# A change to a kernel

A Trainium2 kernel in raw Bass. Each change is traced through the code before it is run; then its result is given, and at the end why.

## The inputs

From the reference program:

~~~python
kernel_name = 'mk_vit_tower_cls_d1_tok_img768_r4_5fd9f2'
~~~

The reference program's inputs, by name, type and shape:

~~~text
x: float32 [64, 3, 96, 96]
cls_tok: float32 [1, 1, 192]
L0_tok_ln_gamma: float32 [3840]
L0_tok_ln_beta: float32 [3840]
L0_tok_W: float32 [3840, 192]
L0_tok_b: float32 [192]
L0_attn_W: float32 [1, 192, 576]
L0_ffn_g1: float32 [192]
L0_ffn_b1: float32 [192]
L0_ffn_g2: float32 [192]
L0_ffn_b2: float32 [192]
L0_ffn_Wr: float32 [192]
L0_ffn_br: float32 []
L0_ffn_Wq: float32 [192, 192]
L0_ffn_bq: float32 [192]
L0_ffn_Wk: float32 [192, 192]
L0_ffn_bk: float32 [192]
L0_ffn_Wv: float32 [192, 192]
L0_ffn_bv: float32 [192]
L0_ffn_Wo: float32 [192, 192]
L0_ffn_bo: float32 [192]
L0_ffn_Wm: float32 [192, 192]
L0_ffn_bm: float32 [192]
L0_ffn_W1: float32 [192, 768]
L0_ffn_bf1: float32 [768]
L0_ffn_W2: float32 [768, 192]
L0_ffn_bf2: float32 [192]
~~~

## The kernel

This version passes the check below. Parts that the changes do not touch are left out, as marked.

~~~python
from contextlib import ExitStack
import concourse.bass as bass
from concourse import mybir
F32 = mybir.dt.float32
BF16 = mybir.dt.bfloat16
ALU = mybir.AluOpType
ACT = mybir.ActivationFunctionType
AX_X = mybir.AxisListType.X
B, C, HW = 64, 3, 96
PS = 16
NP = HW // PS
POS = NP * NP + 1
D = 192
DH2 = D // 2
SH = 5
FEAT = PS * PS * SH * C
HEADS, DH = 12, 16
HH = HEADS // 2
F = 768
FC = F // 128
TOPK = max(1, int(round(0.15 * POS)))
EPS = 1e-5
IB = 16
ITERS = B // IB
UNITS = 2
GI = 3
GROUPS = 3
SLOTS = GI * GROUPS
GT = GI * POS
UT = SLOTS * POS
UR = [min(UT, IB * POS - u * UT) for u in range(UNITS)]
SEL = GI * TOPK
USEL = SEL * GROUPS
HS = HH * SEL
XP = NP * IB
ROWS = PS + 2
MAIN = C * PS * PS
EDGE = 2 * C * PS
WIN = MAIN + 2 * EDGE
KW = MAIN // 128
CH = KW + 2
WCOL = D + 2
CHUNK = [128] * KW + [EDGE, EDGE + 1]
PER = 24
GS = PER // (UNITS * GROUPS)
US = PER // UNITS
TJOBS = 16
TS_ = PER // (TJOBS // 2)
UP = US // FC
TURN = """
    sums.0 patch.3 halo.0 copy.0 copy.1 token.0 patch.4 copy.2 copy.3 patch.5 up.0 norm1.0 copy.4 copy.5
    sums.1 up.1 flip1.0 up.2 token.1 uv.0 up.3 norm1.1 flip1.1 score.0 uv.1 score.1 up.4
    weigh.0 up.5 up.6 weigh.1 attend.0 up.7 attend.1 up.8 squares.0
    norm2.0 up.9 up.10 norm2.1 squares.1 flip2.0 up.11 flip2.1 squares.2
    project.0 down.0 project.1 squares.3 router.0 down.1 router.1 squares.4
    rank.0 down.2 rank.1 squares.5 pool.0 down.3 pool.1 down.4
    pick.0 down.5 pick.1 turn.0 turn.1 query.0 turn.2 turn.3 query.1 turn.4 turn.5
    logits.0 turn.6 turn.7 logits.1 turn.8 turn.9 shares.0 turn.10 turn.11 shares.1 turn.12 turn.13
    flip3.0 turn.14 turn.15 flip3.1 context.0 patch.0 context.1 out.0 patch.1 out.1
    scatter.0 patch.2 scatter.1 norm3.0 norm3.1 flip4.0 flip4.1
"""
def plan(before, after):
    order = []
    for item in TURN.split():
        name, k = item.split(".")
        k = int(k)
        if name in ("up", "down"):
            wanted = before
        elif name in ("halo", "copy", "squares", "turn") or (name == "patch" and k < GROUPS):
            wanted = after
        else:
            wanted = True
        if wanted:
            order.append((name, k))
    return order
def prologue():
    order = [("halo", 0)] + [("copy", n) for n in range(NP)] + [("attn", 0), ("qk", 0)]
    for n in range(NP):
        order += ([("shift", n)] if n < SH else []) + [("squares", n)]
    for j in range(CH):
        order += [("turn", 2 * j), ("turn", 2 * j + 1), ("window", j)]
    return order + [("colsum", 0), ("patch", 0), ("rows", 0), ("patch", 1), ("bias", 0), ("patch", 2), ("ready", 0)]
AFTER_LAST = [("up", n) for n in range(UNITS * FC)] + [("down", n) for n in range(UNITS * GROUPS)]
DIAG = 128 + PS
BAND = DIAG + PS * PS
EROW = (C - 1 + C) * PS
ECOL = (2 * C - 1) * PS + PS // 2
ZC = 2 * D + 2
NEG = -1e30
def vit_tower(nc, A, out):
    x_d, cls_d = A["x"], A["cls_tok"]
    with ExitStack() as ctx:
        def sb(name, shape, dt=F32):
            return ctx.enter_context(nc.sbuf_tensor(name, shape, dt))
        def sem(name):
            return ctx.enter_context(nc.semaphore(name))
        ps = ctx.enter_context(nc.psum_tensor("ps", [128, 8, 512], F32))
        ident = sb("ident", [128, 128])
        ones = sb("ones", [128, 128])
        same = sb("same", [GT, GI, POS])
        before = sb("before", [GT, GI, POS])
        same_sel = sb("same_sel", [GT, GI, TOPK])
        slot_no = sb("slot_no", [GT, GI, TOPK])
        head_mask = sb("head_mask", [DH2, HH, SEL])
        img_of_tok = sb("img_of_tok", [GI, GI, POS], BF16)
# ... lines 106 to 145 left out
        def per_unit(name, shape):
            return [sb(f"{name}{u}", shape) for u in range(UNITS)]
# ... lines 148 to 161 left out
        uT = [shareT[u][0:DH2] for u in range(UNITS)]
        pick = per_unit("pick", [GT, GROUPS, USEL])
        pickT = per_unit("pickT", [USEL, UT])
        zselT = per_unit("zselT", [DH2 + 1, 2, USEL])
# ... lines 166 to 175 left out
        s = {n: sem(n) for n in (
# ... lines 177 to 179 left out
            "colsum_mm colsum_ev token_bias rows_mm bias_mm weights_ready "
            "main_copied edge_copied cnt_ready cnt_used sq_ready tr_a tr_d ev_a ev_d tok_mm m_mu m_sq m_var m_veps "
            "rp_ready m_nmr t1_done h_done bn1 bn1_agg v1_ready r1_ready raw_ev e_done eT_mm eT_a eT_d u_mm u_ev v_mm v_ev s_mm s_max "
            "s_nb at_exp at_sum o_mm h2_done bn2 bn2_agg v2_ready v2b_ready r2_ready z_done hid_done zT_mm zT_a zT_d p_mm p_ev "
            "k_mm k_ev sg_exp sg_add score rank_mm rk1 rk2 rk3 pick_done not_sel sy_done pool_mm al1 al2 al3 mix1 mix2 mix3 "
            "pT_ev zs_mm zs_ev q_mm qb_done l_mm l_max l_nb l_exp l_rcp pr_done prT_mm prT_a prT_d c_mm ctm_done "
            "ctx_done ao_mm ao_ev x_mm hh_done bn3 bn3_agg v3_ready r3_ready z2_done z2T_mm z2T_a z2T_d base1 base2 up_mm gelu_done dn_mm fin_done"
        ).split()}
        STORED = 16 * UNITS * GROUPS
        class Tile:
            def __init__(self, eng, i):
                self.eng, self.i, self.b = eng, i, i * PER
            def wait(self, name, n):
                self.eng.wait_ge(s[name], self.b + n)
            def group(self, name, u, g):
                self.wait(name, US * u + GS * (g + 1))
            def unit(self, name, u):
                self.wait(name, US * (u + 1))
            def before(self, name, n=0):
                if self.i is not FIRST:
                    self.wait(name, -n)
        FIRST = 0
        def turns(eng, do):
            def run(i, order):
                for name, k in order:
                    if name in ("up", "down"):
                        tile = i - 1
                    elif name in ("halo", "copy", "squares", "turn") or (name == "patch" and k < GROUPS):
                        tile = i + 1
                    else:
                        tile = i
                    if name in do:
                        do[name](Tile(eng, tile), k)
            run(-1, prologue())
            run(0, plan(False, True))
            with eng.Fori(1, ITERS - 1) as i:
                run(i, plan(True, True))
            run(ITERS - 1, plan(True, False))
            run(ITERS, AFTER_LAST)
        def bank(u, k):
            return ps[:, 3 * u + k, :]
        def spare(n):
            return ps[:, 6 + n % 2, :]
        def win_src(j, half):
            return spare(half)[0:CHUNK[j], 0:3 * XP].rearrange("p (w h b) -> p b h w", w=3, h=NP)
        def win_dst(j, half):
            v = winT[0:CHUNK[j], j].rearrange("p u t -> p (u t)")[:, 0:IB * POS].rearrange("p (b q) -> p b q", q=POS)[:, :, 1:]
            return v.rearrange("p b (h w) -> p b h w", w=NP)[:, :, :, 3 * half:3 * half + 3]
        def v_bank(u, g):
            return bank(u, 1)[0:GT, g * D:(g + 1) * D] if g < 2 else bank(u, 2)[0:GT, 0:D]
        def o_bank(u, g):
            return bank(u, 0)[0:GT, g * D:(g + 1) * D] if g < 2 else bank(u, 1)[0:GT, 0:D]
        def pool_bank(u, g, n=D + 1, o=0):
            return bank(u, 0)[0:GT, g * 256 + o:g * 256 + n] if g < 2 else bank(u, 1)[0:GT, o:n]
        def x_bank(u, g):
            return bank(u, 0)[0:GT, g * 256:g * 256 + D] if g < 2 else bank(u, 1)[0:GT, 0:D]
        def real(u, g):
            return min(GT, UR[u] - GT * g)
        tok_rows = A["L0_tok_W"].rearrange("(a p f) d -> p a f d", a=2, f=SH * C)
        OFF = [0, 1, -1, PS, -PS]
# ... lines 240 to 243 left out
        def chunked(name):
            return A[name].rearrange("(c p) n -> p c n", c=2)
        def row(name):
            return A[name].rearrange("(a n) -> a n", a=1)
# ... lines 248 to 262 left out
        def _(sp):
            sp.wait_ge(s["strips_zero"], 1)
            def load_images(i):
                for y in range(NP):
                    r0, r1 = max(0, PS * y - 1), min(HW, PS * y + PS + 1)
                    o = r0 - (PS * y - 1)
                    sp.dma_start(strips[IB * y:IB * (y + 1), :, o:o + r1 - r0, :],
                                 x_d[bass.ds(i * IB, IB), :, r0:r1, :]).then_inc(s["x_in"], 16)
# ... lines 271 to 281 left out
            sp.dma_start(w2[:], A["L0_ffn_W2"].rearrange("(c p) n -> p c n", p=128)).then_inc(s["d_big"], 16)
            with sp.Fori(0, ITERS - 1) as i:
                t = Tile(sp, i)
                t.wait("main_copied", PER)
                t.wait("edge_copied", PER)
                load_images(i + 1)
            with sp.Fori(0, ITERS) as i:
                t = Tile(sp, i)
                for u in range(UNITS):
                    for g in range(GROUPS):
                        t.group("fin_done", u, g)
                        sp.dma_start(out_rows[bass.ds(i * (IB * POS) + (u * UT + g * GT), real(u, g)), :],
                                     base[u][0:real(u, g), g, :]).then_inc(s["out_done"], 16)
            sp.wait_ge(s["out_done"], ITERS * STORED)
        @block.gpsimd
        def _(pool):
            g = nc.gpsimd
            done = [0]
            def step(ins):
                done[0] += 1
                ins.then_inc(s["c_pool"], 1)
                pool.wait_ge(s["c_pool"], done[0])
            step(g.memset(strips[:, :, 0, :], 0.0))
            g.memset(strips[:, :, ROWS - 1, :], 0.0).then_inc(s["strips_zero"], 1)
            def select(view, src, pattern, base, cm, op, fill=0.0):
                step(g.affine_select(out=view, in_=src, compare_op=op, fill=fill, base=base,
                                     pattern=pattern, channel_multiplier=cm))
            def blocks(view, step_, width, n, inner):
                step(g.memset(view, 1.0))
                select(view, view, [[-step_, n], *[[0, k] for k in inner]], 0, 1, ALU.is_ge)
                select(view, view, [[step_, n], *[[0, k] for k in inner]], width - 1, -1, ALU.is_ge)
# ... lines 313 to 328 left out
            st5 = strips[:].rearrange("p c y (w x) -> p c y w x", x=PS)
            def halo(t, _):
                pool.wait_ge(s["x_in"], (t.i + 1) * (16 * NP))
                if t.i is FIRST:
                    pool.wait_ge(s["pads_zero"], 4)
                t.before("tr_a")
                t.before("tr_d")
                for a in range(2):
                    src = st5[:, :, a * (ROWS - 1), :, :].rearrange("p c w x -> p w c x")
                    g.tensor_copy(w5[:, :, 0, a, :, :], src).then_inc(s["edge_copied"], PER // 4)
                for a in range(2):
                    x0 = PS - 1 if a == 0 else PS
                    src = strips[:, :, 1:PS + 1, x0:x0 + PS * (NP - 2) + 1:PS].rearrange("p c y w -> p w c y")
                    g.tensor_copy(w5[:, 1 - a:NP - a, 1, a, :, :], src).then_inc(s["edge_copied"], PER // 4)
            def rsqrt(t, u, src, dst, name, ready):
                t.unit(name, u)
                g.tensor_tensor(dst, src, minus_half[0:GT, 0:GROUPS], ALU.pow).then_inc(s[ready], US)
            def sums(t, u):
                rsqrt(t, u, mom[u][:, 3, :], mom[u][:, 4, :], "m_veps", "rp_ready")
            def token(t, u):
                rsqrt(t, u, sc[u][:, 0, :], sc[u][:, 1, :], "v1_ready", "r1_ready")
            def attend(t, u):
                t.unit("v2_ready", u)
                t.unit("v2b_ready", u)
                g.tensor_tensor(sc[u][:, 4:6, :], sc[u][:, 2:4, :],
                                minus_half[0:GT, 0:1].broadcast_to((GT, 2 * GROUPS)).rearrange("p (a g) -> p a g", a=2),
                                ALU.pow).then_inc(s["r2_ready"], US)
            def pool_(t, u):
                t.unit("mix1", u)
                g.tensor_tensor(tmp[u][:, :, 0:D], tmp[u][:, :, 0:D], proj[u][:, :, D:2 * D], ALU.add).then_inc(s["mix2"], US)
            def shares(t, u):
                t.unit("l_rcp", u)
                g.tensor_tensor(pr[u][:], pr[u][:], lsc[u][:, 3, :].rearrange("p (x a) -> p x a", a=1)
                                .broadcast_to((HS, 2 * GROUPS, GT)), ALU.mult).then_inc(s["pr_done"], US)
            def scatter(t, u):
                rsqrt(t, u, sc[u][:, 6, :], sc[u][:, 7, :], "v3_ready", "r3_ready")
                if t.i is not FIRST:
                    pool.wait_ge(s["out_done"], t.i * STORED)
                g.tensor_tensor(base[u][:], h[u][:], hid[u][:], ALU.add).then_inc(s["base1"], US)
                t.unit("base1", u)
                g.tensor_tensor(base[u][:], base[u][:], bf2_all[:].rearrange("p (a d) -> p a d", a=1)
                                .broadcast_to((GT, GROUPS, D)), ALU.add).then_inc(s["base2"], US)
            def constants(t, _):
                for a in range(1, 1 + UNITS):
                    u = a - 1
                    step(g.memset(pick[u][:], 0.0))
                    step(g.memset(eT[u][DH2:, 0, :], 1.0))
                    step(g.memset(z2T[u][DH2:, 0, :], 1.0))
# ... lines 377 to 395 left out
                g.memset(cr[:, 1, :, 0:1], 0.0).then_inc(s["consts_done"], 1)
            turns(pool, dict(attn=constants, halo=halo, sums=sums, token=token, attend=attend, pool=pool_,
                             shares=shares, scatter=scatter))
        @block.scalar
        def _(act):
            a_ = nc.scalar
            def copy(dst, src, name, n, scale=1.0):
                a_.activation(dst, src, ACT.Copy, scale=scale).then_inc(s[name], n)
            def copy_window(t, w):
                if w == 0:
                    act.wait_ge(s["x_in"], (t.i + 1) * (16 * NP))
                    t.before("tr_a")
                    t.before("tr_d")
                copy(wins[:, w, 0:MAIN].rearrange("p (c y x) -> p c y x", c=C, y=PS),
                     strips[:, :, 1:PS + 1, PS * w:PS * (w + 1)], "main_copied", GS)
            def squares(t, w):
                if w == 0:
                    t.wait("edge_copied", PER)
                t.wait("main_copied", GS * (w + 1))
                if w > 0:
                    t.wait("cnt_used", GS * w)
                else:
                    t.before("cnt_used")
                a_.activation(wcnt[:], wins[:, w, 0:WIN], ACT.Square).then_inc(s["cnt_ready"], GS)
            def window(t, j):
                if j in (3, 7):
                    t_ = j // 2
                    act.wait_ge(s["window_mm"], j + 1)
                    n = 128 if j < KW else EDGE
                    copy(w_eff[0:n, j - 1:j + 1, 0:D], ps[0:n, t_, 0:2 * D].rearrange("p (c n) -> p c n", c=2), "window_a", 1)
            def turn(t, n):
                j, half = n // 2, n % 2
                t.wait("tr_d" if half else "tr_a", TS_ * (j + 1))
                if n == 0:
                    t.before("tok_mm")
                copy(win_dst(j, half), win_src(j, half), "ev_d" if half else "ev_a", TS_)
            def patch(t, n):
                u, g = divmod(n, GROUPS)
                t.group("tok_mm", u, g)
                if n == 0:
                    t.before("h_done")
                copy(raw[u][:, g, :], spare(n)[0:GT, 0:WCOL], "raw_ev", GS)
            def flip1(t, u):
                t.wait("eT_mm", US * u + US // 2)
                copy(eT[u][0:DH2, 0, :], bank(u, 0)[0:DH2, 0:UT], "eT_a", US)
            def uv(t, u):
                for m in range(2):
                    t.wait("u_mm", US * u + US // 2 * (m + 1))
                    copy(uT[u][:, m, :], bank(u, 2 - 2 * m)[0:DH2, 0:UT], "u_ev", US // 2)
            def score(t, u):
                t.unit("s_nb", u)
                for g in range(GROUPS):
                    a_.activation(at[u][:, g, :], bank(u, 0)[0:GT, g * GT:(g + 1) * GT], ACT.Exp, bias=sc[u][:, 9, g:g + 1],
                                  scale=D ** -0.5, accum_out=sc[u][:, 10, g:g + 1]).then_inc(s["at_exp"], GS)
            def weigh(t, u):
                t.unit("at_sum", u)
                for g in range(GROUPS):
                    t.group("v_mm", u, max(g, 1))
                    copy(vs[u][:, g, 0:D], v_bank(u, g), "v_ev", GS, sc[u][:, 11, g:g + 1])
            def flip2(t, u):
                t.wait("zT_mm", US * u + US // 2)
                copy(eT[u][0:DH2, 0, :], bank(u, 2)[0:DH2, 0:UT], "zT_a", US)
            def project(t, u):
                for g in range(GROUPS):
                    t.group("p_mm", u, g)
                    copy(proj[u][:, g, :], bank(u, g)[0:GT, 0:ZC], "p_ev", GS)
                t.unit("p_ev", u)
                a_.activation(sc[u][:, 12, :], proj[u][:, :, ZC - 1], ACT.Exp, scale=-1.0).then_inc(s["sg_exp"], US)
                for m in range(2):
                    t.wait("k_mm", US * u + US // 2 * (m + 1))
                    copy(uT[u][:, m, :], bank(u, m)[0:DH2, 0:UT], "k_ev", US // 2)
            def router(t, u):
                t.unit("score", u)
                for g in range(GROUPS):
                    copy(sy[u][:, g, :], proj[u][:, g, D:2 * D + 1], "sy_done", GS, sc[u][:, 13, g:g + 1])
            def pick_(t, u):
                t.unit("zs_mm", u)
                copy(zselT[u][0:DH2], bank(u, 2)[0:DH2, 0:128].rearrange("p (c n) -> p c n", c=2)[:, :, 0:USEL], "zs_ev", US)
                copy(pickT[u][:], bank(u, 2)[0:USEL, 128:128 + UT], "pT_ev", US)
            def logits(t, u):
                t.unit("l_nb", u)
                for k in range(2 * GROUPS):
                    c, g = k // GROUPS, k % GROUPS
                    a_.activation(pr[u][:, k, :], bank(u, c)[0:HS, g * GT:(g + 1) * GT], ACT.Exp,
                                  bias=lsc[u][:, 1, k:k + 1], scale=DH ** -0.5,
                                  accum_out=lsc[u][:, 2, k:k + 1]).then_inc(s["l_exp"], US // 6)
            def flip3(t, u):
                t.wait("prT_mm", US * u + US // 2)
                copy(prT[u][:, 0, :], bank(u, 0)[0:GT, 0:GROUPS * HS], "prT_a", US)
            def out_(t, u):
                t.unit("ao_mm", u)
                copy(ao[u][:], bank(u, 2)[0:USEL, 0:D], "ao_ev", US)
            def flip4(t, u):
                t.wait("z2T_mm", US * u + US // 2)
                copy(z2T[u][0:DH2, 0, :], bank(u, 2)[0:DH2, 0:UT], "z2T_a", US)
            def up(t, k):
                u, m = divmod(k, FC)
                t.wait("up_mm", US * u + UP * (m + 1))
                if k == 0:
                    t.before("dn_mm")
                a_.activation(gelu_t[u][:, m, :], spare(m)[:, 0:UR[u]], ACT.Gelu).then_inc(s["gelu_done"], UP)
            def ready(t, _):
                act.wait_ge(s["weights_ready"], 1)
# ... lines 499 to 501 left out
        def _(dve):
            v = nc.vector
            done = [0]
            def step(ins):
                done[0] += 1
                ins.then_inc(s["c_dve"], 1)
                dve.wait_ge(s["c_dve"], done[0])
# ... lines 509 to 534 left out
            def attn(t, _):
                for k, dst in ((0, w_qT), (1, w_kT)):
                    dve.wait_ge(s["attn_mm"], 1 + k)
                    v.tensor_copy(dst[:], ps[0:DH2, k, 0:2 * D].rearrange("p (c n) -> p c n", c=2)).then_inc(s["attn_ev"], 1)
            def qk(t, _):
                dve.wait_ge(s["qk_mm"], 1)
                v.tensor_copy(w_qk[:], ps[0:DH2, 2, 0:2 * D].rearrange("p (c n) -> p c n", c=2)).then_inc(s["qk_ev"], 1)
            def shift(t, k):
                dve.wait_ge(s["beta_mm"], k + 1)
                view = w_raw[:, :, C * k:C * (k + 1)]
                gam = gb_raw[:, 0, :, C * k:C * (k + 1)].rearrange("p a (f n) -> p a f n", n=1).broadcast_to((128, 2, C, D))
                v.tensor_tensor(view, view, gam, ALU.mult).then_inc(s["gamma_done"], 1)
            def window(t, j):
                if j in (1, 5):
                    dve.wait_ge(s["window_mm"], j + 1)
                    v.tensor_copy(w_eff[:, j - 1:j + 1, 0:D], ps[:, j // 2, 0:2 * D].rearrange("p (c n) -> p c n", c=2))\
                        .then_inc(s["window_d"], 1)
                if j == 0:
                    dve.wait_ge(s["count_mm"], 1)
                    v.tensor_copy(w_eff[:, 0:KW, D].rearrange("p (c a) -> p c a", c=C),
                                  ps[:, 4, 0:2].rearrange("p (b a) -> p b a", b=1).broadcast_to((128, C, 2))).then_inc(s["count_ev"], 1)
            def colsum_(t, _):
                dve.wait_ge(s["colsum_mm"], 1)
                v.tensor_copy(colsum[:], ps[0:GT, 5, 0:D]).then_inc(s["colsum_ev"], 1)
                dve.wait_ge(s["d_small"], 16 * len(small))
                v.tensor_tensor(rows1[:, 1, :], ps[0:1, 5, 256:256 + D], rows1[:, 1, :], ALU.add).then_inc(s["token_bias"], 1)
            def rows(t, _):
                dve.wait_ge(s["rows_mm"], 1)
                step(v.tensor_tensor(wz[DH2:, 0, 0:ZC], ps[0:1, 0, 0:ZC], wz_b[:, 0:ZC], ALU.add))
                step(v.tensor_tensor(wz[DH2:, 0, ZC:], ps[0:1, 1, 0:2 * D], wz_b[:, ZC:], ALU.add))
                for j in range(2):
                    step(v.tensor_tensor(w1[DH2:, 0, j * 384:(j + 1) * 384], ps[0:1, 2 + j, 0:384], w1_b[:, j * 384:(j + 1) * 384], ALU.add))
                for c in range(2):
                    step(v.tensor_scalar(wz[0:DH2, c, :], wz[0:DH2, c, :], gcol[:, 0, c:c + 1], None, ALU.mult))
                    step(v.tensor_scalar(w1[0:DH2, c, :], w1[0:DH2, c, :], gcol[:, 2, c:c + 1], None, ALU.mult))
            def bias(t, _):
                dve.wait_ge(s["bias_mm"], 1)
                v.tensor_copy(tok_bias[:], ps[0:GT, 4, 0:D]).then_inc(s["weights_ready"], 1)
            def ready(t, _):
                dve.wait_ge(s["weights_ready"], 1)
                dve.wait_ge(s["consts_done"], 1)
            def squares(t, w):
                t.wait("cnt_ready", GS * (w + 1))
                if t.i is FIRST and w == 0:
                    dve.wait_ge(s["counts_done"], 5)
                v.tensor_tensor_reduce(wcnt[:], wcnt[:], counts[:], 1.0, 0.0, ALU.mult, ALU.add,
                                       wins[:, w, WIN:WIN + 1]).then_inc(s["cnt_used"], GS)
            def sums(t, u):
                m = mom[u]
                t.unit("raw_ev", u)
                v.tensor_scalar(m[:, 0, :], raw[u][:, :, D], 1.0 / FEAT, None, ALU.mult).then_inc(s["m_mu"], US)
                t.unit("m_mu", u)
                v.tensor_tensor(m[:, 1, :], m[:, 0, :], m[:, 0, :], ALU.mult).then_inc(s["m_sq"], US)
                t.unit("m_sq", u)
                v.scalar_tensor_tensor(out=m[:, 2, :], in0=raw[u][:, :, D + 1], scalar=1.0 / FEAT, in1=m[:, 1, :],
                                       op0=ALU.mult, op1=ALU.subtract).then_inc(s["m_var"], US)
                t.unit("m_var", u)
                v.tensor_scalar(m[:, 3, :], m[:, 2, :], 0.0, EPS, ALU.max, ALU.add).then_inc(s["m_veps"], US)
            def stats(t, u, src, written, name, agg, outs):
                for g in range(GROUPS):
                    t.group(written, u, g)
                    v.bn_stats(bn[u][:, g, :], src[u][:, g, :]).then_inc(s[name], GS)
                t.unit(name, u)
                v.tensor_copy(mom[u][:, 1, :], bn[u][:, :, 0]).then_inc(s[agg], US // 4)
                for g in range(GROUPS):
                    v.bn_aggr(mv[u][:, g, :], bn[u][:, g, :]).then_inc(s[agg], US // 4)
                for ready, dst, fac, add in outs:
                    t.unit(agg, u)
                    v.tensor_scalar(sc[u][:, dst, :], mv[u][:, :, 1], fac, add, ALU.mult, ALU.add).then_inc(s[ready], US)
            def normalise(u, src, r, name):
                for g in range(GROUPS):
                    v.tensor_scalar(e[u][:, g, :], src[u][:, g, :], mv[u][:, g, 0:1], sc[u][:, r, g:g + 1],
                                    ALU.subtract, ALU.mult).then_inc(s[name], GS)
            def token(t, u):
                m = mom[u]
                t.unit("rp_ready", u)
# ... lines 611 to 621 left out
                stats(t, u, h, "h_done", "bn1", "bn1_agg", [("v1_ready", 0, 1.0, EPS)])
            def norm1(t, u):
                t.unit("r1_ready", u)
                normalise(u, h, 1, "e_done")
            def flip1(t, u):
                t.unit("eT_mm", u)
                v.tensor_copy(eT[u][0:DH2, 1, :], bank(u, 1)[0:DH2, 0:UT]).then_inc(s["eT_d"], US)
            def score(t, u):
                t.unit("s_mm", u)
                v.tensor_reduce(sc[u][:, 8, :], bank(u, 0)[0:GT, 0:UT].rearrange("p (g q) -> p g q", g=GROUPS), AX_X,
                                ALU.max).then_inc(s["s_max"], US)
                t.unit("s_max", u)
                v.tensor_scalar(sc[u][:, 9, :], sc[u][:, 8, :], -(D ** -0.5), None, ALU.mult).then_inc(s["s_nb"], US)
            def weigh(t, u):
                t.unit("at_exp", u)
                v.reciprocal(sc[u][:, 11, :], sc[u][:, 10, :]).then_inc(s["at_sum"], US)
            def attend(t, u):
                for g in range(GROUPS):
                    t.group("o_mm", u, max(g, 1))
                    v.tensor_tensor(h[u][:, g, :], h[u][:, g, :], o_bank(u, g), ALU.add).then_inc(s["h2_done"], GS)
                stats(t, u, h, "h2_done", "bn2", "bn2_agg",
                      [("v2_ready", 2, 1.0, EPS), ("v2b_ready", 3, 1.0 + EPS, EPS * EPS)])
            def norm2(t, u):
                t.unit("r2_ready", u)
                normalise(u, h, 5, "z_done")
            def flip2(t, u):
                t.unit("zT_mm", u)
                v.tensor_copy(eT[u][0:DH2, 1, :], bank(u, 1)[0:DH2, 0:UT]).then_inc(s["zT_d"], US)
                for g in range(GROUPS):
                    v.tensor_scalar(hid[u][:, g, :], h[u][:, g, :], mv[u][:, g, 0:1], sc[u][:, 4, g:g + 1],
                                    ALU.subtract, ALU.mult).then_inc(s["hid_done"], GS)
            def router(t, u):
                q = sc[u]
                t.unit("sg_exp", u)
                v.tensor_scalar(q[:, 14, :], q[:, 12, :], 1.0, None, ALU.add).then_inc(s["sg_add"], US)
                t.unit("sg_add", u)
                v.reciprocal(q[:, 13, :], q[:, 14, :]).then_inc(s["score"], US)
            def rank(t, u):
                m = mom[u]
                for g in range(GROUPS):
# ... lines 662 to 673 left out
                for g in range(GROUPS):
                    v.scalar_tensor_tensor(out=pick[u][:, g, g * SEL:(g + 1) * SEL], in0=slot_no[:].rearrange("p i j -> p (i j)"),
                                           scalar=m[:, 2, g:g + 1], in1=same_sel[:].rearrange("p i j -> p (i j)"),
                                           op0=ALU.is_equal, op1=ALU.mult).then_inc(s["pick_done"], GS)
                v.tensor_scalar(m[:, 5, :], m[:, 2, :], float(TOPK), None, ALU.is_ge).then_inc(s["not_sel"], US)
            def pool_(t, u):
# ... lines 680 to 688 left out
                for g in range(GROUPS):
                    v.scalar_tensor_tensor(out=tmp[u][:, g, 0:D], in0=pool_bank(u, g, D), scalar=q[:, 8, g:g + 1], in1=bm_all[:],
                                           op0=ALU.mult, op1=ALU.add).then_inc(s["mix1"], GS)
            def query(t, u):
                t.unit("q_mm", u)
                for c in range(2):
                    src = bank(u, 2)[0:DH2, 64 * c:64 * c + USEL].rearrange("p (g a j) -> p g a j", g=GROUPS, a=1)
                    v.tensor_tensor(qblk[u][:, c].rearrange("p g (h j) -> p g h j", h=HH),
                                    src.broadcast_to((DH2, GROUPS, HH, SEL)),
                                    head_mask[:].rearrange("p (a h) j -> p a h j", a=1).broadcast_to((DH2, GROUPS, HH, SEL)),
                                    ALU.mult).then_inc(s["qb_done"], US // 2)
            def logits(t, u):
                q = lsc[u]
                t.unit("l_mm", u)
                v.tensor_reduce(q[:, 0, :].rearrange("p (c g) -> p c g", c=2),
                                ps[0:HS, 3 * u:3 * u + 2, 0:UT].rearrange("p c (g k) -> p c g k", g=GROUPS),
                                AX_X, ALU.max).then_inc(s["l_max"], US)
                t.unit("l_max", u)
                v.tensor_scalar(q[:, 1, :], q[:, 0, :], -(DH ** -0.5), None, ALU.mult).then_inc(s["l_nb"], US)
            def shares(t, u):
                t.unit("l_exp", u)
                v.reciprocal(lsc[u][:, 3, :], lsc[u][:, 2, :]).then_inc(s["l_rcp"], US)
                t.unit("mix2", u)
                t.unit("not_sel", u)
                t.unit("hid_done", u)
                for g in range(GROUPS):
                    v.scalar_tensor_tensor(out=hid[u][:, g, :], in0=tmp[u][:, g, 0:D], scalar=mom[u][:, 5, g:g + 1],
                                           in1=hid[u][:, g, :], op0=ALU.mult, op1=ALU.add).then_inc(s["mix3"], GS)
            def flip3(t, u):
                t.unit("prT_mm", u)
                v.tensor_copy(prT[u][:, 1, :], bank(u, 1)[0:GT, 0:GROUPS * HS]).then_inc(s["prT_d"], US)
            def context(t, u):
                t.unit("c_mm", u)
                v.tensor_tensor(ctm[u].rearrange("p (c g n) -> p c g n", c=2, g=GROUPS),
                                ps[0:DH2, 3 * u:3 * u + 2, 0:GROUPS * HS].rearrange("p c (g n) -> p c g n", g=GROUPS),
                                head_mask[:].rearrange("p (a b h) j -> p a b (h j)", a=1, b=1)
                                .broadcast_to((DH2, 2, GROUPS, HS)), ALU.mult).then_inc(s["ctm_done"], US)
                t.unit("ctm_done", u)
                v.tensor_reduce(ctxT[u][0:DH2].rearrange("p c (g j) -> p (c g) j", g=GROUPS),
                                ctm[u].rearrange("p (x h j) -> p x j h", h=HH, j=SEL), AX_X, ALU.add).then_inc(s["ctx_done"], US)
            def scatter(t, u):
                for g in range(GROUPS):
                    t.group("x_mm", u, max(g, 1))
                    t.group("mix3", u, g)
                    v.tensor_tensor(hid[u][:, g, :], hid[u][:, g, :], x_bank(u, g), ALU.add).then_inc(s["hh_done"], GS)
                stats(t, u, hid, "hh_done", "bn3", "bn3_agg", [("v3_ready", 6, 1.0, EPS)])
            def norm3(t, u):
                t.unit("r3_ready", u)
                normalise(u, hid, 7, "z2_done")
            def flip4(t, u):
                t.unit("z2T_mm", u)
                v.tensor_copy(z2T[u][0:DH2, 1, :], bank(u, 1)[0:DH2, 0:UT]).then_inc(s["z2T_d"], US)
            def down(t, k):
                u, g = divmod(k, GROUPS)
                n = real(u, g)
                t.group("dn_mm", u, g)
                t.unit("base2", u)
                v.tensor_tensor(base[u][0:n, g, :], spare(k)[0:n, 0:D], base[u][0:n, g, :], ALU.add).then_inc(s["fin_done"], GS)
            turns(dve, dict(attn=attn, qk=qk, shift=shift, window=window, colsum=colsum_, rows=rows, bias=bias, ready=ready,
                            squares=squares, sums=sums, token=token, norm1=norm1, flip1=flip1, score=score, weigh=weigh,
                            attend=attend, norm2=norm2, flip2=flip2, router=router, rank=rank, pool=pool_, query=query,
                            logits=logits, shares=shares, flip3=flip3, context=context, scatter=scatter, norm3=norm3,
                            flip4=flip4, down=down))
        @block.tensor
        def _(pe):
            t = nc.tensor
            def attn(tile, _):
                pe.wait_ge(s["shifts_ready"], 1)
                pe.wait_ge(s["d_attn"], 16)
                for k in range(2):
                    for c in range(2):
                        for m in range(2):
                            last = t.transpose(ps[0:DH2, k, m * D + c * DH2:m * D + (c + 1) * DH2],
                                               w_attn[:, c, k * D + m * DH2:k * D + (m + 1) * DH2], ident[0:DH2, 0:DH2])
                    last.then_inc(s["attn_mm"], 1)
            def qk(tile, _):
                pe.wait_ge(s["attn_ev"], 2)
                for m in range(2):
                    for c in range(2):
                        last = t.matmul(ps[0:DH2, 2, m * D:(m + 1) * D], w_qT[:, c, m * DH2:(m + 1) * DH2], w_kT[:, c, :],
                                        start=(c == 0), stop=(c == 1))
                last.then_inc(s["qk_mm"], 1)
            def shift(tile, k):
                if k == 0:
                    pe.wait_ge(s["d_gb"], 32)
                pe.wait_ge(s[f"d_tok{k}"], 16)
                for f in range(C * k, C * (k + 1)):
                    for a in range(2):
                        last = t.matmul(ps[0:1, 5, 256:256 + D], gb_raw[:, 1, a, f:f + 1], w_raw[:, a, f, :],
                                        start=(f == 0 and a == 0), stop=(f == SH * C - 1 and a == 1))
                last.then_inc(s["beta_mm"], 1)
            def moves(k, a):
                for half in range(2):
                    by = OFF[k] + 128 * (a - half)
                    if abs(by) >= 128:
                        continue
                    if k == 1:
                        yield half, band_left[:, by - 1 + 128:by - 1 + 256]
                    elif k == 2:
                        yield half, band_right[:, by + 1:by + 1 + 128]
                    else:
                        yield half, band[:, DIAG + by:DIAG + by + 128]
            def window(tile, j):
                if j == 0:
                    pe.wait_ge(s["gamma_done"], SH)
                    pe.wait_ge(s["bands_done"], 2)
                    pe.wait_ge(s["qk_ev"], 1)
                    for a in range(2):
                        mats = [m for k in range(SH) for _, m in moves(k, a)]
# ... lines 798 to 801 left out
                if j < KW:
                    c, a = divmod(j, 2)
                    terms = [(m, w_raw[:, half, C * k + c, :]) for k in range(SH) for half, m in moves(k, a)]
                else:
                    o = o[0:EDGE]
                    terms = []
                    for q, side, k, first, stp in edges:
                        if q != j - KW:
                            continue
                        for c in range(C):
                            at_ = side * (EDGE // 2) + c * PS
                            if q == 1:
                                for half in range(2):
                                    lo = ECOL - at_ - half * (PS // 2)
                                    terms.append((col_sel[:, side, lo:lo + EDGE], w_raw[:, half, C * k + c, :]))
                            else:
                                lo = EROW - at_
                                terms.append((row_sel[:, side, lo:lo + EDGE], w_raw[:, side, C * k + c, :]))
                for n, (m, w) in enumerate(terms):
                    last = t.matmul(o, m, w, start=(n == 0), stop=(n == len(terms) - 1))
                last.then_inc(s["window_mm"], 1)
            def colsum_(tile, _):
                pe.wait_ge(s["window_a"], 2)
                pe.wait_ge(s["window_d"], 2)
                pe.wait_ge(s["count_ev"], 1)
                for j in range(CH):
                    n = min(CHUNK[j], 128) if j < KW else EDGE
                    last = t.matmul(ps[0:GT, 5, 0:D], ones[0:n, 0:GT], w_eff[0:n, j, 0:D], start=(j == 0), stop=(j == CH - 1))
                last.then_inc(s["colsum_mm"], 1)
            def rows(tile, _):
                pe.wait_ge(s["d_small"], 16 * len(small))
                for j, (src, k, lo, hi) in enumerate(((wz, 1, 0, ZC), (wz, 1, ZC, ZC + 2 * D), (w1, 3, 0, 384), (w1, 3, 384, 768))):
                    for c in range(2):
                        last = t.matmul(ps[0:1, j, 0:hi - lo], gcol[:, k, c:c + 1], src[0:DH2, c, lo:hi], start=(c == 0), stop=(c == 1))
                last.then_inc(s["rows_mm"], 1)
            def bias(tile, _):
                pe.wait_ge(s["token_bias"], 1)
                pe.wait_ge(s["consts_done"], 1)
                for j in range(2):
                    last = t.matmul(ps[0:GT, 4, 0:D], cls_rows[:, j, :], rows1[:, j, :], start=(j == 0), stop=(j == 1))
                last.then_inc(s["bias_mm"], 1)
            def ready(tile, _):
                pe.wait_ge(s["weights_ready"], 1)
                pe.wait_ge(s["d_big"], 16)
            def to_columns(tile, u, src, done, name, banks):
                for c in range(2):
                    for g in range(GROUPS):
                        if c == 0:
                            tile.group(done, u, g)
                        last = t.transpose(bank(u, banks[c])[0:DH2, g * GT:(g + 1) * GT],
                                           src[u][:, g, c * DH2:(c + 1) * DH2], ident[0:GT, 0:GT])
                    last.then_inc(s[name], US // 2)
            def turn(tile, n):
                j, half = n // 2, n % 2
                if n == 0:
                    tile.wait("main_copied", PER)
                    tile.wait("edge_copied", PER)
                if j == CH - 1:
                    tile.wait("cnt_used", PER)
                if j > 0:
                    tile.wait("ev_d" if half else "ev_a", TS_ * j)
                elif tile.i is not FIRST:
                    if type(tile.i) is int and tile.i == 1:
                        tile.wait("raw_ev", half * GS - GS)
                    else:
                        pe.wait_ge(s["fin_done"], tile.b - 2 * PER + PER + half * GS - GS)
                for w in range(3):
                    last = t.transpose(spare(half)[0:CHUNK[j], w * XP:(w + 1) * XP],
                                       wins[:, 3 * half + w, sum(CHUNK[:j]):sum(CHUNK[:j + 1])], ident[0:XP, 0:XP])
                last.then_inc(s["tr_d" if half else "tr_a"], TS_)
            def patch(tile, n):
                u, g = divmod(n, GROUPS)
                if n == 0:
                    tile.wait("ev_a", PER)
                    tile.wait("ev_d", PER)
                if tile.i is FIRST and n == 0:
                    pe.wait_ge(s["pads_zero"], 4)
                if n >= 2:
                    tile.wait("raw_ev", GS * (n - 1))
                for j in range(CH):
                    last = t.matmul(spare(n)[0:GT, 0:WCOL], winT[0:CHUNK[j], j, u, g * GT:(g + 1) * GT],
                                    w_eff[0:CHUNK[j], j, :], start=(j == 0), stop=(j == CH - 1))
                last.then_inc(s["tok_mm"], GS)
            def flip1(tile, u):
                to_columns(tile, u, e, "e_done", "eT_mm", (0, 1))
            def uv(tile, u):
                tile.unit("eT_a", u)
                tile.unit("eT_d", u)
                for m in range(2):
                    for c in range(2):
                        last = t.matmul(bank(u, 2 - 2 * m)[0:DH2, 0:UT], w_qk[:, c, m * DH2:(m + 1) * DH2], eT[u][0:DH2, c, :],
                                        start=(c == 0), stop=(c == 1))
                    last.then_inc(s["u_mm"], US // 2)
                for g in range(GROUPS - 1):
                    value(tile, u, g)
            def value(tile, u, g):
                for c in range(2):
                    last = t.matmul(v_bank(u, g), eT[u][0:DH2, c, g * GT:(g + 1) * GT], w_attn[:, c, 2 * D:3 * D],
                                    start=(c == 0), stop=(c == 1))
                last.then_inc(s["v_mm"], GS)
            def score(tile, u):
                tile.unit("u_ev", u)
                for g in range(GROUPS):
                    o = bank(u, 0)[0:GT, g * GT:(g + 1) * GT]
                    cols = slice(g * GT, (g + 1) * GT)
                    t.matmul(o, img_of_tok[:].rearrange("p i q -> p (i q)"), other_img[:].rearrange("p i q -> p (i q)"),
                             start=True, stop=False)
                    for c in range(2):
                        last = t.matmul(o, eT[u][0:DH2, c, cols], uT[u][:, c, cols], start=False, stop=(c == 1))
                last.then_inc(s["s_mm"], US)
                value(tile, u, GROUPS - 1)
            def attend(tile, u):
                for g in range(GROUPS):
                    tile.group("v_ev", u, g)
                    t.matmul(o_bank(u, g), at[u][:, g, :], vs[u][:, g, 0:D], start=True, stop=True).then_inc(s["o_mm"], GS)
            def flip2(tile, u):
                to_columns(tile, u, e, "z_done", "zT_mm", (2, 1))
            def project(tile, u):
                tile.unit("zT_a", u)
                tile.unit("zT_d", u)
                for g in range(GROUPS):
                    o = bank(u, g)[0:GT, 0:ZC]
                    t.matmul(o, eT[u][0:DH2 + 1, 0, g * GT:(g + 1) * GT], wz[:, 0, 0:ZC], start=True, stop=False)
                    t.matmul(o, eT[u][0:DH2, 1, g * GT:(g + 1) * GT], wz[0:DH2, 1, 0:ZC], start=False, stop=True)\
                        .then_inc(s["p_mm"], GS)
                for m in range(2):
# ... lines 928 to 931 left out
                    t.matmul(o, wz[0:DH2, 1, cols], eT[u][0:DH2, 1, :], start=False, stop=True).then_inc(s["k_mm"], US // 2)
            def rank(tile, u):
                tile.unit("score", u)
                tile.unit("p_ev", u)
                for g in range(GROUPS):
                    last = t.transpose(bank(u, 2)[0:GT, g * GT:(g + 1) * GT], sc[u][:, 13, g:g + 1].broadcast_to((GT, GT)),
                                       ident[0:GT, 0:GT])
                last.then_inc(s["rank_mm"], US)
            def pool_(tile, u):
                tile.unit("k_ev", u)
                for g in range(GROUPS):
                    tile.group("sy_done", u, g)
                    last = t.matmul(pool_bank(u, g), same[:].rearrange("p i q -> p (i q)"), sy[u][:, g, :], start=True, stop=True)
                last.then_inc(s["pool_mm"], US)
            def pick_(tile, u):
                for c in range(2):
                    for g in range(GROUPS):
                        if c == 0:
                            tile.group("pick_done", u, g)
                        last = t.matmul(bank(u, 2)[0:DH2, 64 * c + g * SEL:64 * c + (g + 1) * SEL],
                                        e[u][:, g, c * DH2:(c + 1) * DH2], pick[u][:, g, g * SEL:(g + 1) * SEL],
                                        start=True, stop=True)
                for g in range(GROUPS):
                    last = t.transpose(bank(u, 2)[0:USEL, 128 + g * GT:128 + (g + 1) * GT], pick[u][:, g, :], ident[0:GT, 0:GT])
                last.then_inc(s["zs_mm"], US)
            def query(tile, u):
                tile.unit("zs_ev", u)
                tile.unit("pT_ev", u)
                for m in range(2):
                    o = bank(u, 2)[0:DH2, 64 * m:64 * m + USEL]
                    cols = slice(ZC + D + m * DH2, ZC + D + (m + 1) * DH2)
                    t.matmul(o, wz[:, 0, cols], zselT[u][:, 0, :], start=True, stop=False)
                    last = t.matmul(o, wz[0:DH2, 1, cols], zselT[u][0:DH2, 1, :], start=False, stop=True)
                last.then_inc(s["q_mm"], US)
            def logits(tile, u):
                tile.unit("qb_done", u)
                for c in range(2):
                    for g in range(GROUPS):
                        o = bank(u, c)[0:HS, g * GT:(g + 1) * GT]
                        t.matmul(o, img_of_sel[:].rearrange("p h i j -> p (h i j)"), other_img[:].rearrange("p i q -> p (i q)"),
                                 start=True, stop=False)
                        last = t.matmul(o, qblk[u][:, c, g, :], uT[u][:, c, g * GT:(g + 1) * GT], start=False, stop=True)
                last.then_inc(s["l_mm"], US)
            def flip3(tile, u):
                tile.unit("pr_done", u)
                for c in range(2):
                    for g in range(GROUPS):
                        last = t.transpose(bank(u, c)[0:GT, g * HS:(g + 1) * HS], pr[u][:, c * GROUPS + g, :],
                                           ident[0:HS, 0:HS])
                    last.then_inc(s["prT_mm"], US // 2)
            def context(tile, u):
                tile.unit("prT_a", u)
                tile.unit("prT_d", u)
                for c in range(2):
                    for g in range(GROUPS):
                        last = t.matmul(bank(u, c)[0:DH2, g * HS:(g + 1) * HS], proj[u][:, g, c * DH2:(c + 1) * DH2],
                                        prT[u][:, c, g * HS:(g + 1) * HS], start=True, stop=True)
                last.then_inc(s["c_mm"], US)
            def out_(tile, u):
                tile.unit("ctx_done", u)
                t.matmul(bank(u, 2)[0:USEL, 0:D], ctxT[u][:, 0, :], wo[:, 0, :], start=True, stop=False)
                t.matmul(bank(u, 2)[0:USEL, 0:D], ctxT[u][0:DH2, 1, :], wo[0:DH2, 1, :], start=False, stop=True)\
                    .then_inc(s["ao_mm"], US)
            def scatter(tile, u):
                tile.unit("ao_ev", u)
                for g in range(GROUPS):
                    t.matmul(x_bank(u, g), pickT[u][:, g * GT:(g + 1) * GT], ao[u][:], start=True, stop=True)\
                        .then_inc(s["x_mm"], GS)
            def flip4(tile, u):
                to_columns(tile, u, e, "z2_done", "z2T_mm", (2, 1))
            def up(tile, k):
                u, m = divmod(k, FC)
                if m == 0:
                    tile.unit("z2T_a", u)
                    tile.unit("z2T_d", u)
                if k >= 2:
                    tile.wait("gelu_done", UP * (k - 1))
                elif type(tile.i) is int and tile.i == ITERS - 1:
                    pe.wait_ge(s["fin_done"], tile.b + k * GS - GS)
                else:
                    pe.wait_ge(s["raw_ev"], tile.b + 2 * PER + k * GS - GS)
                o = spare(m)[:, 0:UR[u]]
                t.matmul(o, w1[:, 0, m * 128:(m + 1) * 128], z2T[u][:, 0, 0:UR[u]], start=True, stop=False)
                t.matmul(o, w1[0:DH2, 1, m * 128:(m + 1) * 128], z2T[u][0:DH2, 1, 0:UR[u]], start=False, stop=True)\
                    .then_inc(s["up_mm"], UP)
            def down(tile, k):
                u, g = divmod(k, GROUPS)
                n = real(u, g)
                if k == 0:
                    tile.wait("gelu_done", PER)
                if k >= 2:
                    tile.wait("fin_done", GS * (k - 1))
                for m in range(FC):
                    last = t.matmul(spare(k)[0:n, 0:D], gelu_t[u][:, m, g * GT:g * GT + n], w2[:, m, :],
                                    start=(m == 0), stop=(m == FC - 1))
                last.then_inc(s["dn_mm"], GS)
            turns(pe, dict(attn=attn, qk=qk, shift=shift, window=window, colsum=colsum_, rows=rows, bias=bias, ready=ready, turn=turn, patch=patch, flip1=flip1, uv=uv, score=score, attend=attend, flip2=flip2, project=project,
                           rank=rank, pool=pool_, pick=pick_, query=query, logits=logits, flip3=flip3, context=context,
                           out=out_, scatter=scatter, flip4=flip4, up=up, down=down))
_INS = ['x', 'cls_tok', 'L0_tok_ln_gamma', 'L0_tok_ln_beta', 'L0_tok_W', 'L0_tok_b', 'L0_attn_W', 'L0_ffn_g1', 'L0_ffn_b1',
        'L0_ffn_g2', 'L0_ffn_b2', 'L0_ffn_Wr', 'L0_ffn_br', 'L0_ffn_Wq', 'L0_ffn_bq', 'L0_ffn_Wk', 'L0_ffn_bk', 'L0_ffn_Wv',
        'L0_ffn_bv', 'L0_ffn_Wo', 'L0_ffn_bo', 'L0_ffn_Wm', 'L0_ffn_bm', 'L0_ffn_W1', 'L0_ffn_bf1', 'L0_ffn_W2', 'L0_ffn_bf2']
def kernel(**inputs):
    import numpy as _np
    import concourse.bacc as _bacc
    from concourse import mybir as _mybir
    from concourse.bass_utils import run_bass_kernel_spmd as _run
    nc = _bacc.Bacc("TRN2", target_bir_lowering=False, num_devices=1)
    arrays, args = {}, {}
    for name in _INS:
        a = _np.ascontiguousarray(inputs[name])
        if a.ndim == 0:
            a = a.reshape(1)
        arrays[f"in_{name}_dram"] = a
        args[name] = nc.dram_tensor(f"in_{name}_dram", a.shape, _mybir.dt.from_np(a.dtype), kind="ExternalInput").ap()
    out = nc.dram_tensor("out_0_dram", (B, POS, D), _mybir.dt.float32, kind="ExternalOutput").ap()
    vit_tower(nc, args, out)
    r = _run(nc, [arrays], core_ids=[0])
    return r.results[0]["out_0_dram"]
~~~

## The check

Each version is built for the chip and then run in the instruction-level simulator with its race detector on. The run must end, and the outputs must be finite and agree with the reference within bounds. A version can fail by a data race, a semaphore race, a deadlock, NaN or inf, wrong values, a read of memory that it has not written, or a refusal by the build. The simulator fills memory that was never written with NaN and refuses most reads of bytes that still belong to an earlier tile.

## Change 1, to the kernel above

~~~diff
--- before.py
+++ after.py
@@ -48,16 +48,15 @@
 TS_ = PER // (TJOBS // 2)
 UP = US // FC
 TURN = """
-    sums.0 patch.3 halo.0 copy.0 copy.1 token.0 patch.4 copy.2 copy.3 patch.5 up.0 norm1.0 copy.4 copy.5
-    sums.1 up.1 flip1.0 up.2 token.1 uv.0 up.3 norm1.1 flip1.1 score.0 uv.1 score.1 up.4
-    weigh.0 up.5 up.6 weigh.1 attend.0 up.7 attend.1 up.8 squares.0
-    norm2.0 up.9 up.10 norm2.1 squares.1 flip2.0 up.11 flip2.1 squares.2
-    project.0 down.0 project.1 squares.3 router.0 down.1 router.1 squares.4
-    rank.0 down.2 rank.1 squares.5 pool.0 down.3 pool.1 down.4
-    pick.0 down.5 pick.1 turn.0 turn.1 query.0 turn.2 turn.3 query.1 turn.4 turn.5
-    logits.0 turn.6 turn.7 logits.1 turn.8 turn.9 shares.0 turn.10 turn.11 shares.1 turn.12 turn.13
-    flip3.0 turn.14 turn.15 flip3.1 context.0 patch.0 context.1 out.0 patch.1 out.1
-    scatter.0 patch.2 scatter.1 norm3.0 norm3.1 flip4.0 flip4.1
+    sums.0 patch.3 halo.0 copy.0 token.0 patch.4 copy.1 norm1.0 patch.5 copy.2
+    sums.1 up.0 flip1.0 up.1 token.1 uv.0 up.2 norm1.1 up.3 flip1.1 score.0 uv.1 weigh.0 up.4
+    score.1 copy.3 attend.0 up.5 weigh.1 up.6 up.7 attend.1 copy.4 norm2.0 up.8 up.9 up.10 flip2.0 up.11 squares.0 down.0
+    project.0 norm2.1 router.0 flip2.1 squares.1 project.1 router.1 copy.5 squares.2
+    rank.0 pool.0 down.1 rank.1 squares.3 pool.1 down.2
+    pick.0 squares.4 turn.0 turn.1 query.0 pick.1 turn.2 turn.3 logits.0 query.1 squares.5 turn.4 turn.5
+    logits.1 down.3 shares.0 down.4 flip3.0 turn.6 turn.7 context.0 shares.1 down.5 flip3.1 turn.8 turn.9
+    out.0 turn.10 turn.11 context.1 scatter.0 turn.12 turn.13 out.1 turn.14 turn.15
+    patch.0 scatter.1 norm3.0 patch.1 flip4.0 patch.2 norm3.1 flip4.1
 """
 def plan(before, after):
     order = []
~~~

### Trace

1. The diff has one hunk, the `TURN` string. fixes the scope: it alters no buffer, shape or semaphore name, only the order in which the PE, ScalarE and VectorE queues issue items.
   - Line 1: `copy.1`..`copy.5` are spread out; `up.0` moves after `patch.5`.
   - Lines 2-3: `weigh.0` comes before `score.1`, and `attend.0` before `weigh.1`. `norm2.0`, `flip2.0` and `down.0` come early.
   - Lines 4-5: unit 0 runs ahead of unit 1 in `project`, `router`, `rank` and `pool`; `down.1`, `down.2` and `squares.*` are interleaved.
   - Lines 6-9: `turn`, `down.3`..`down.5`, `logits`, `shares`, `context`, `out` and `scatter` are interleaved.
   - Last line: `patch.0`..`patch.2` sit among `norm3` and `flip4`.
   Places touched: PSUM spare banks 6 and 7 (`patch`, `up`, `down`, `turn`), unit banks 0-5, `wins`, `wcnt`, `winT`, `raw`, `gelu_t`, `base`, and cumulative semaphores shared by the two units.

2. Are all items still present? New list: `copy` 0,1,2,3,4,5; `squares` 0,1,2,3,4,5; `up` 0..11; `down` 0..5; `turn` 0..15; `patch` 3,4,5 and 0,1,2. Each unit item (`sums`, `token`, `norm1`, `flip1`, `uv`, `score`, `weigh`, `attend`, `norm2`, `flip2`, `project`, `router`, `rank`, `pool`, `pick`, `query`, `logits`, `shares`, `flip3`, `context`, `out`, `scatter`, `norm3`, `flip4`) needs .0 and .1. `flip3.1`, `scatter.0`, `scatter.1`, `out.0`, `out.1`, `context.0`, `context.1` are there. Nothing is missing.

3. Do shared counters still increase unit 0 first? `tile.unit(name, u)` waits b + 12(u+1). For each name the .0 item precedes .1 on every engine, and an engine's own increments come in that order. Counters with one producing engine therefore keep meaning. `bn1_agg` and others come from DVE alone; `edge_copied` from Pool alone. This closes.

4. Spare banks: `up` k=0 in a middle trip (tile i-1) waits `raw_ev` at (i-1)·24 + 48 + 0 - 4 = 24i + 20, the fifth patch evacuation of tile i (`patch.4`, bank 6). `up.1` waits 24i+24, `patch.5`, bank 7. In the new order `patch.5` precedes `up.0` on both PE and ScalarE, so both waits are reachable. `up.k` for k>=2 waits `gelu_done` 2(k-1), the evacuation two earlier in the same bank.

5. `down.0` now comes directly after `up.11` and `squares.0` in the list, writing bank 6. It waits `gelu_done` PER = 24, after all 12 Gelu reads, which covers both banks. `down.1` writes bank 7, already drained. `down.2` waits `fin_done` 4, DVE's read of bank 6. `squares.0` touches no PSUM. This closes.

6. `turn.0`, tile i+1, overwrites bank 6, previously used by `down`. In the old order all `down` items preceded `turn.0`. In the new order `down.3`, `down.4` and `down.5` follow `turn.0`..`turn.5`. `turn.0` for tile i+1 with symbolic i waits `pe.wait_ge(s["fin_done"], tile.b - 2 * PER + PER + half * GS - GS)`. With tile.b = 24(i+1) this is 24i + 24 - 48 + 24 + 0 - 4 = 24i - 4. `down` belongs to tile i-1, with base 24(i-1): its six increments of 4 bring `fin_done` to 24i. So 24i-4 means five of six downs, `down.4` included, have been drained by DVE.

7. Can that wait be met on PE's queue? PE is in order. `turn.0` stands before `down.3` and `down.4` in the same queue. DVE's `down.3` waits `t.group("dn_mm", u, g)`, which only PE's `down.3` raises. At `turn.0` PE has issued `down.0`, `down.1` and `down.2`, so `fin_done` can reach at most 24(i-1) + 12 = 24i - 12. The wait asks for 24i - 4.

   Run for the first loop trip i = 1: tile = 2, b = 48; wait = 48 - 48 + 24 - 4 = 20. `down` tile 0 gives 4, 8, 12 before `turn.0`. 12 < 20. `fin_done` is raised only in DVE's `down` among the printed lines, and the block bodies left out for other engines are not shown raising it. No other printed increment supplies the missing 8.

8. Could the branch be bypassed? `tile.i is not FIRST`: in the loop the tile index is an expression i+1, not the integer 0, so the wait is taken. `type(tile.i) is int and tile.i == 1` holds only for `run(0, plan(False, True))`, where `raw_ev` is waited instead: b = 24, half 0 gives 20, half 1 gives 24. There it means tile 0's patches: the prologue gives `patch.0`..`patch.2` of tile 0 and `plan(False, True)` runs `patch.3`..`patch.5` first, total 24. That trip proceeds.

   ITERS = 64 // 16 = 4, and `Fori(1, 3)` runs trips 1 and 2, so the loop body does execute.

9. Does PE reach `turn.0` in trip 1, or does something stop it sooner? `copy.3`..`copy.5` and `squares.*` are ScalarE and DVE items. ScalarE `squares.0` waits `edge_copied` (Pool `halo.0`, first line) and `main_copied` 4. `squares.1` waits `cnt_used` 4, from DVE `squares.0`, which DVE reaches in the same list order. `copy.5` precedes `squares.2` on ScalarE, and `squares.5` needs main_copied 24, present.

   `halo` of tile i+1 waits `x_in`, loaded by sp after tile i's copies: met. It also waits `t.before("tr_a")`, the previous tile's turns, met in the previous trip.

10. Order checks for the rearranged unit items. `weigh.0` before `score.1`: ScalarE `weigh` waits `at_sum` from DVE `weigh.0`, which waits `at_exp` from ScalarE `score.0`; each precedes. It also needs `v_mm` groups from PE `uv.0` and `score.0`. On PE, `score.1` precedes `attend.0`, and DVE `score.1` precedes its `attend.0`. `pick.0` on PE needs `pick_done` from DVE `rank.0`, earlier. `turn.0` itself is the first item waiting on a later item.

    Bank reuse across units is separate (`3 * u + k`), so unit reordering gives no overlap. DVE scratch is per unit. Where `rank` and `pool_` bodies are left out, no count is claimed.

11. Is the blocked wait ever released by another engine? ScalarE `turn.0` waits `tr_a`, raised by PE `turn.0`, so ScalarE stops there. DVE passes `squares.4` and goes on toward `query.0`, waiting for `q_mm` from PE, which PE issues after `turn.1`. DVE's `down.3` lies further still. The cycle is PE `turn.0` -> `fin_done` -> DVE `down.4` -> `dn_mm` -> PE `down.4` behind `turn.0`. It closes regardless of timing.

12. Before that point no unordered access turned up: the spare-bank hand-overs in steps 4 and 5 each have a wait. The hazard of `down` and `turn` sharing banks 6 and 7 would arise only past `turn.0`, which PE never issues in trip 1. The forecast is a hang in the first loop trip, with `fin_done` at 12 and the wait at 20, certain on every schedule.

Verdict before the run: it deadlocks (chance of passing: 2 in 100).

### Result

The version deadlocked.

~~~text
DeadlockException: Deadlock detected!
simulate(): machine quiescent with 11 timeline(s) still parked — deadlock:
  Core 0: DVE waits for PE, PE waits for DVE.
  The program has branches, so an instruction said to be still to come may never run.
  Core 0: DVE is stuck at I-1860 (EventSemaphore, just before kernel.py:695): q_mm (Sem209) is 24 and must be >= 36. PE I-3286 (Matmult, kernel.py:963) would add 12, but comes 11 instructions after I-3272, where PE is stuck; 3 more instructions would add to it.
  Core 0: PE is stuck at I-3272 (Matmult, kernel.py:868): fin_done (Sem240) is 12 and must be >= 20. DVE I-1762 (TensorTensor, kernel.py:745) adds 4 on each pass of its loop, and DVE is stuck in that loop at I-1860; 17 more instructions would add to it.
  Core 0: SP is stuck at I-4001 (FusedRegOps, just before kernel.py:292): fin_done (Sem240) is 12 and must be >= 16. DVE I-1762 (TensorTensor, kernel.py:745) adds 4 on each pass of its loop, and DVE is stuck in that loop at I-1860; 17 more instructions would add to it.
  Core 0: ACT is stuck at I-922 (EventSemaphore, just before kernel.py:402): tr_a (Sem142) is 48 and must be >= 51. PE I-3274 (Matmult, kernel.py:868) would add 3, but comes 2 instructions after I-3272, where PE is stuck; 7 more instructions would add to it.
  Core 0: PL is stuck at I-41
~~~

## Trying a fix

Step 7 found it: PE's message line shows fin_done at 12, needing 20, in `turn.0`, while `down.3` and `down.4` stand behind it in `TURN`; `turn.1` likewise needs `down.5`. All three must precede `turn.0`, because loosening the wait would let both overwrite banks 6 and 7.

~~~diff
--- before.py
+++ after.py
@@ -54,6 +54,6 @@
     project.0 norm2.1 router.0 flip2.1 squares.1 project.1 router.1 copy.5 squares.2
     rank.0 pool.0 down.1 rank.1 squares.3 pool.1 down.2
-    pick.0 squares.4 turn.0 turn.1 query.0 pick.1 turn.2 turn.3 logits.0 query.1 squares.5 turn.4 turn.5
-    logits.1 down.3 shares.0 down.4 flip3.0 turn.6 turn.7 context.0 shares.1 down.5 flip3.1 turn.8 turn.9
+    pick.0 down.3 squares.4 down.4 down.5 turn.0 turn.1 query.0 pick.1 turn.2 turn.3 logits.0 query.1 squares.5 turn.4 turn.5
+    logits.1 shares.0 flip3.0 turn.6 turn.7 context.0 shares.1 flip3.1 turn.8 turn.9
     out.0 turn.10 turn.11 context.1 scatter.0 turn.12 turn.13 out.1 turn.14 turn.15
     patch.0 scatter.1 norm3.0 patch.1 flip4.0 patch.2 norm3.1 flip4.1
~~~

With all six `down` items ahead of `turn.0`, fin_done reaches 24 in trip 1, meeting 20 for `turn.0` and 24 for `turn.1`. The last drains then precede both reused banks. Every unit keeps its own item order, and `squares.5` still precedes `turn.14`. No buffer or count changes. The remaining risk is a hazard in left-out lines that rested on the old order across units, hidden so far by the deadlock. Chance of passing: 88 in 100.

The patched version passed the check.

The run confirms that moving the three downs ends the deadlock and bares no second fault; the patched version was not run on a chip. It cures the fault and gives up placing `down.3`..`down.5` among `logits`, `shares` and `flip3`. "All three must precede `turn.0`" is too strong: `turn.0` waits for 20, which `down.4` completes, and `down.5` only has to precede `turn.1`. That looser order was not run.

## Why change 1 failed

An in-order queue cannot pass a wait that its own later items must satisfy. The rule is in the code and the message. The previous order protected the wait: all six downs stood before `turn.0`, so the five that its count assumed had been issued. A chip would hang too; the Trainium skill's hang page lists an unsatisfiable set of semaphore waits as a cause.

The trace in hindsight. The forecast was right, by the right cause. Steps 6 and 7 decided it, and both hold. Step 11's parked engines match.

Step 1 is false where it says "`up.0` moves after `patch.5`": the old list already had `patch.5 up.0`. Nothing rested on it.

Step 7 limited its claim about who raises `fin_done` to the printed lines. The message names DVE's `down` at I-1762 and counts 17 more adders. DVE's queue holds 18 downs, six in the loop, six in the last trip and six in `AFTER_LAST`, so the count leaves no adder for another engine.

Step 12's bank hazard between `down` and `turn` was never reached, not run. The patched version does not have it: all six downs precede `turn.0`, and the turns' `fin_done` waits cover the last drain of each bank.

To carry over. When a static issue order shared by in-order engines is rearranged, recompute every cumulative wait whose count assumed which items came earlier, and check that neither its producers nor any item that they wait for, on any engine, stands behind the wait on the waiting queue.
